# A change to a kernel

A Trainium2 kernel in raw Bass. Each change is traced through the code before it is run; then its result is given, and at the end why.

## The inputs

From the reference program:

~~~python
kernel_name = 'mk_prb_d1_jaxref_r4_a749c7'
~~~

The reference program's inputs, by name, type and shape:

~~~text
L0_attn_x: float32 [8, 512, 256]
L0_attn_Wq: float32 [256, 1024]
L0_attn_Wk: float32 [256, 1024]
L0_attn_Wv: float32 [256, 1024]
L0_attn_proj: float32 [64, 64]
L0_attn_Wo: float32 [1024, 256]
L0_attn_bo: float32 [256]
L0_ffn_g1: float32 [256]
L0_ffn_g2: float32 [256]
L0_ffn_wq: float32 [256, 256]
L0_ffn_wk: float32 [256, 64]
L0_ffn_wv: float32 [256, 64]
L0_ffn_wo: float32 [256, 256]
L0_ffn_gate: float32 [256, 4]
L0_ffn_w1: float32 [4, 256, 768]
L0_ffn_w2: float32 [4, 768, 256]
L0_ffn_w3: float32 [4, 256, 768]
~~~

## The kernel

This version passes the check below. Parts that the changes do not touch are left out, as marked.

~~~python
from contextlib import ExitStack
import concourse.bass as bass
from concourse import mybir
F32 = mybir.dt.float32
F32R = mybir.dt.float32r
BF16 = mybir.dt.bfloat16
ALU = mybir.AluOpType
ACT = mybir.ActivationFunctionType
AX = mybir.AxisListType.X
P = 128
B, S, D = 8, 512, 256
NJ = S // P
KT = D // P
LN_EPS = 1e-5
RMS_EPS = 1.1920928955078125e-07
LIN_EPS = 1e-6
NH, NKV, HD = 16, 4, 16
NU = NH // 2
NQ = NH // 4
PARTS_Q = ((0, 0), (16, 1), (48, 0))
PARTS_K = ((0, 0), (16, 0), (48, 1))
SHIFT_ROW = 32
P_OFF = (0, 512, 1024, 896)
# ... lines 24 to 30 stand in the diff
    def __init__(self, sem, per):
        self.sem, self.per, self.b, self.k = sem, per, 0, 0
    def start(self, b):
        self.b, self.k = b, 0
    def link(self, eng, ins):
        self.k += 1
        assert self.k <= self.per, "more steps than counted"
        ins.then_inc(self.sem, 1)
        eng.wait_ge(self.sem, self.b * self.per + self.k)
    def end(self):
        assert self.k == self.per, (self.k, self.per)
def first(b):
    return isinstance(b, int) and b == 0
def mm3(nc, out, lh, ll, rh, rl, start, stop):
    nc.tensor.matmul(out, lh, rh, start=start, stop=False)
    nc.tensor.matmul(out, lh, rl, start=False, stop=False)
    return nc.tensor.matmul(out, ll, rh, start=False, stop=stop)
def softmax_attention(nc, x, g1, wq, wk, wv, wo, ident_d, mask_d, cos_d, sin_d, qk_d, y2_d):
    x_v = x.rearrange("b (j p) d -> b p j d", p=P)
    y2_v = y2_d.rearrange("b (j p) d -> b p j d", p=P)
    qk_v = qk_d.rearrange("h (T p) t -> p T h t", p=P)
    with ExitStack() as ctx:
        def sb(name, shape, dt=F32):
            return ctx.enter_context(nc.sbuf_tensor(name, shape, dt))
        def sem(name):
            return ctx.enter_context(nc.semaphore(name))
        ident = sb("ident", [P, P])
# ... lines 58 to 60 left out
        cos = sb("cos", [P, S])
        sin = sb("sin", [P, S])
        g1c = sb("g1c", [P, KT])
        WQ, WK, WV = 2 * D, 4 * 64, NKV * HD
        wA = [sb(f"wA{i}", [P, KT, WQ + WK + WV], F32R) for i in range(2)]
        wO = [sb(f"wO{i}", [P, KT, D], F32R) for i in range(2)]
        zrow = sb("zrow", [2, 1, S])
        x_sb = sb("x_sb", [P, NJ, D])
# ... lines 69 to 74 left out
        mhalf = sb("mhalf", [P, 2 * NJ])
        xr = sb("xr", [P, NJ, D])
        xrT = [sb(f"xrT{i}", [P, KT, S], F32R) for i in range(2)]
        rc = sb("rc", [P, 3, S])
        rs = sb("rs", [P, 3, S])
# ... lines 80 to 89 left out
        oT = sb("oT", [P, 2, S])
# ... lines 91 to 94 left out
        ps = ctx.enter_context(nc.psum_tensor("ps", [P, 8, 512], F32))
        FRONT, MAXB, EXPB, PVB, TAILB = 0, 1, 4, 6, 7
        consts_loaded = sem("consts_loaded")
        weights_loaded = sem("weights_loaded")
        pool_prep = Steps(sem("pool_prep_step"), 1)
        dve_prep = Steps(sem("dve_prep_step"), 3)
        weights_ready = sem("weights_ready")
        zeros_ready = sem("zeros_ready")
        mask_turned = sem("mask_turned")
        x_loaded = sem("x_loaded")
# ... lines 105 to 107 left out
        ln_steps = Steps(sem("ln_step"), 6)
# ... lines 109 to 112 left out
        parts_steps = Steps(sem("parts_step"), 6)
# ... lines 114 to 125 left out
        ot_psum = sem("ot_psum")
        ot_recip = sem("ot_recip")
        ot_evac = sem("ot_evac")
# ... lines 129 to 184 left out
        def load_stacks(sp, f, e, par, half):
# ... lines 186 to 189 left out
            elif first(f):
                sp.wait_ge(zeros_ready, 1)
            if half == 0:
                sp.wait_ge(parts_stored, 16 * 3 * (f + 1))
            sp.dma_start(q[SHIFT_ROW:SHIFT_ROW + 65:64, us, :],
                         zrow[:].broadcast_to([2, NU // 2, S])).then_inc(stacked[half], 16)
            for a in range(2):
                for r, h in PARTS_Q:
                    src = qk_d[h, 0:NH * HD, :].rearrange("(u a c) t -> a c u t", a=2, c=HD)
                    sp.dma_start(q[64 * a + r:64 * a + r + HD, us, :], src[a][:, us, :]).then_inc(stacked[half], 16)
                for r, h in PARTS_K:
                    src = qk_d[h, NH * HD:(NH + NKV) * HD, :].rearrange("(g c) t -> c g t", c=HD)
                    sp.dma_start(k[64 * a + r:64 * a + r + HD, a, gs, :], src[:, gs, :]).then_inc(stacked[half], 16)
        def pe_part(pe, f, m, e, t, par):
            for what, n, k in order(f, m, e, t):
                if what == "front":
                    bank = ps[:, FRONT, :]
# ... lines 207 to 252 left out
                elif what == "exp":
# ... lines 254 to 258 left out
                    at = 0
# ... lines 260 to 333 left out
        def dve_part(dve, f, m, e, t, par):
# ... lines 335 to 339 left out
            for what, n, k in order(f, m, e, t):
                bank = ps[:, FRONT, :]
# ... lines 342 to 356 left out
                elif what == "rows":
# ... lines 358 to 360 left out
                    for j in range(NJ):
                        nc.vector.tensor_scalar(xr[:, j, :], x_sb[:, j, :], mv[:, j, 0:1], sc[:, j:j + 1],
                                                ALU.subtract, ALU.mult).then_inc(xr_ready, 1)
                elif what == "front":
                    if n < KT:
                        dve.wait_ge(front_hi, KT * f + n + 1)
                        nc.vector.tensor_tensor(xrT[1][:, n, :], bank, xrT[0][:, n, :].bitcast(F32),
                                                ALU.subtract).then_inc(front_evac, 1)
                    elif n < 8:
# ... lines 370 to 373 left out
                        nc.vector.tensor_tensor((rs if rot else rc)[:, T, :], bank, (sin if rot else cos)[:],
                                                ALU.mult).then_inc(front_evac, 1)
# ... lines 376 to 379 left out
                elif what == "max":
# ... lines 381 to 384 left out
                    src = ps[:, MAXB + i % 3, 0:w * len(heads)].rearrange("p (a k) -> p a k", k=w)
                    if len(heads) == 2:
                        dst = negm[:, j, n:n + NU + 1:NU]
                    else:
                        dst = negm[:, j, heads[0] * NU + n:heads[0] * NU + n + 1]
                    nc.vector.tensor_reduce(dst, src, AX, ALU.max, negate=True).then_inc(max_evac, 1)
# ... lines 391 to 395 left out
                elif what == "ot":
                    dve.wait_ge(ot_psum, NQ * e + n + 1)
                    o = ps[:, TAILB, :].rearrange("p (j s c) -> p j s c", j=NJ, s=4)
                    nc.vector.reciprocal(rsum[:], o[:, :, :, HD]).then_inc(ot_recip, 1)
                    dve.wait_ge(ot_recip, NQ * e + n + 1)
                    nc.vector.tensor_tensor(on2[:, :, n * 64:(n + 1) * 64].rearrange("p j (s c) -> p j s c", s=4),
                                            o[:, :, :, 0:HD], rsum[:].unsqueeze(3).broadcast_to([P, NJ, 4, HD]),
                                            ALU.mult).then_inc(ot_evac, 1)
                elif what == "tail":
                    if n < KT:
                        dve.wait_ge(tail_hi, KT * t + n + 1)
                        nc.vector.tensor_tensor(o2T[1][:, n, :], ps[:, TAILB, :], o2T[0][:, n, :].bitcast(F32),
                                                ALU.subtract).then_inc(tail_evac, 1)
# ... lines 409 to 415 left out
        def pool_part(pool, f, m, e, t, par):
            if f is None:
                return
            if not first(f):
                pool.wait_ge(xr_ready, NJ * f)
            pool.dma_start(x_sb[:], x_v[f]).then_inc(x_loaded, 16)
            pool.wait_ge(stats_ready, f + 1)
            nc.gpsimd.tensor_tensor(inv[:].rearrange("p a j -> p (a j)"), vin[:].rearrange("p a j -> p (a j)"),
                                    mhalf[:], ALU.pow).then_inc(roots_ready, 1)
            parts_steps.start(f)
            for T in range(3):
                pool.wait_ge(front_evac, NF * f + 2 * T + 4)
                if T == 0 and not first(f):
                    pool.wait_ge(parts_stored, 16 * 3 * f)
                parts_steps.link(pool, nc.gpsimd.tensor_tensor(qk[:, 0, T, :], rc[:, T, :], rs[:, T, :], ALU.add))
                parts_steps.link(pool, nc.gpsimd.tensor_tensor(rc[:, T, :], rc[:, T, :], rs[:, T, :], ALU.add))
                nc.gpsimd.tensor_tensor(qk[:, 1, T, :], rc[:, T, :], qk[:, 0, T, :].bitcast(F32),
                                        ALU.subtract).then_inc(parts_ready, 1)
            parts_steps.end()
# ... lines 435 to 448 left out
        def _(sp):
            sp.dma_start(ident[:], ident_d).then_inc(consts_loaded, 16)
# ... lines 451 to 455 left out
            sp.dma_start(raw[:, :, D:D + WV], wk.rearrange("(k p) n -> p k n", p=P)).then_inc(weights_loaded, 16)
            sp.dma_start(raw[:, :, D + WV:D + 2 * WV], wv.rearrange("(k p) n -> p k n", p=P)).then_inc(weights_loaded, 16)
            sp.dma_start(on2[:, 0:KT, :], wo.rearrange("(k p) n -> p k n", p=P)).then_inc(weights_loaded, 16)
            program(sp, sync_part)
            sp.wait_ge(y2_stored, 16 * B)
        @block.tensor
        def _(pe):
            pe.wait_ge(consts_loaded, 16 * 5)
            nc.tensor.transpose(ps[:, TAILB, 0:P], mask, ident[:]).then_inc(mask_turned, 1)
            pe.wait_ge(weights_ready, 2)
            pe.wait_ge(zeros_ready, 1)
# ... lines 467 to 471 left out
        def _(pool):
# ... lines 473 to 481 left out
            last.then_inc(zeros_ready, 1)
            program(pool, pool_part)
        @block.vector
        def _(dve):
# ... lines 486 to 499 left out
            for kt in range(KT):
# ... lines 501 to 504 left out
                for src, at, n in ((qv, D, D), (kv, WQ + P, WV), (kv, WQ + P + WV, WV)):
                    dst = hi[:, kt, at:at + n].rearrange("p (h c) -> p h c", c=HD)
                    nc.vector.tensor_scalar(dst[:, :, 0:8], src[:, :, 8:16], -1.0, None, ALU.mult)
                    nc.vector.tensor_copy(dst[:, :, 8:16], src[:, :, 0:8])
                for at in (WQ, WQ + WV):
                    nc.vector.tensor_copy(hi[:, kt, at:at + WV], raw[:, kt, D:D + WV])
            dve_prep.link(dve, nc.vector.tensor_copy(wO[0][:], on2[:, 0:KT, :]))
            for kt in range(KT):
                h32 = hi[:, kt, :].bitcast(F32)
                qv = raw[:, kt, 0:D].rearrange("p (h c) -> p h c", c=HD)
                kv = raw[:, kt, D:D + WV].rearrange("p (h c) -> p h c", c=HD)
                for src, at, n in ((raw[:, kt, 0:D], 0, D), (raw[:, kt, D:D + WV], WQ, WV),
                                   (raw[:, kt, D:D + WV], WQ + WV, WV), (raw[:, kt, D + WV:D + 2 * WV], WQ + WK, WV)):
                    nc.vector.tensor_tensor(lo[:, kt, at:at + n], src, h32[:, at:at + n], ALU.subtract)
                for src, at, n in ((qv, D, D), (kv, WQ + P, WV), (kv, WQ + P + WV, WV)):
                    dst = lo[:, kt, at:at + n].rearrange("p (h c) -> p h c", c=HD)
                    h = h32[:, at:at + n].rearrange("p (h c) -> p h c", c=HD)
                    nc.vector.scalar_tensor_tensor(out=dst[:, :, 0:8], in0=src[:, :, 8:16], scalar=-1.0, in1=h[:, :, 0:8],
                                                   op0=ALU.mult, op1=ALU.subtract)
                    nc.vector.tensor_tensor(dst[:, :, 8:16], src[:, :, 0:8], h[:, :, 8:16], ALU.subtract)
            dve_prep.link(dve, nc.vector.tensor_tensor(wO[1][:], on2[:, 0:KT, :], wO[0][:].bitcast(F32), ALU.subtract))
            dve.wait_ge(zeros_ready, 1)
# ... lines 527 to 532 left out
def linear_attention(nc, x, wq, wk, wv, proj, wo, bo, ident_d, y2_d, z_d, r1_d):
    def tiles(ap):
        return ap.rearrange("b (j p) d -> b p j d", p=P)
    x_v, y2_v, z_v, r1_v = map(tiles, (x, y2_d, z_d, r1_d))
    with ExitStack() as ctx:
        def sb(name, shape, dt=F32):
            return ctx.enter_context(nc.sbuf_tensor(name, shape, dt))
        def sem(name):
            return ctx.enter_context(nc.semaphore(name))
        ident = sb("ident2", [P, P])
        pblk = sb("pblk", [P, P])
        bob = sb("bob", [P, D])
        mhalf = sb("mhalf2", [P, NJ])
        WQ, WK, WV = ([sb(f"{n}{i}", [P, KT, INNER], F32R) for i in range(2)] for n in ("WQ", "WK", "WV"))
        WO = [sb(f"WO{i}", [P, NP_, D], F32R) for i in range(2)]
        x_sb = sb("x2_sb", [P, NJ, D])
        xn = sb("xn", [P, NJ, D])
        st = sb("st2", [P, NJ, 6])
        pad = sb("pad2", [P, 1])
        mv = sb("mv2", [P, NJ, 2])
        vin = sb("vin2", [P, NJ])
        inv = sb("inv2", [P, NJ])
        xb = sb("xb", [P, NJ, D])
# ... lines 556 to 570 stand in the diff
        turned = sem("w_turned")
        turned_copied = sem("w_turned_copied")
        folded = sem("w_folded")
        hi_made = sem("w_hi_made")
        lo_made = sem("w_lo_made")
        pool_lo_made = sem("w_pool_lo_made")
# ... lines 577 to 582 stand in the diff
        xn_ready = sem("xn_ready")
        r1_ready = sem("r1_ready")
        r1_stored = sem("r1_stored")
        xb_ready = sem("xb_ready")
        ring_psum = sem("ring_psum")
        t_hi = sem("t_hi")
# ... lines 589 to 607 stand in the diff
                eng.wait_ge(ring_evac_dve, NRD * base + KT + u + 1)
            elif u < 16 and u % 4 >= 2:
                eng.wait_ge(ring_evac_act, NRA * base + 2 * (u // 4) + u % 4 - 1)
            elif u < 16:
                eng.wait_ge(ring_evac_dve, NRD * base + KT + 2 * (u // 4) + u % 4 + 1)
            else:
                eng.wait_ge(ring_evac_dve, NRD * base + KT + 8 + (u - 16) + 1)
        def pe_turn(pe, n):
            for kt in range(KT):
                if not first(n):
                    ring_free(pe, n - 1, NR - KT + kt)
                if kt == 0:
                    pe.wait_ge(xn_ready, NJ * n + NJ)
# ... lines 621 to 626 stand in the diff
                j, w, half = u // 4, (WK, WK, WV, WV)[u % 4], u % 2
                ring_free(pe, b, u)
                for kt in range(KT):
                    l = [xnT[i][:, kt, j * P:(j + 1) * P] for i in range(2)]
# ... lines 631 to 695 stand in the diff
                nc.scalar.copy(xnT[0][:, kt, :], ps[:, RING + kt, :]).then_inc(t_hi, 1)
        def act_part(act, b, n):
            if not first(b):
                act.wait_ge(kv_psum, b)
# ... lines 700 to 732 stand in the diff
                last = nc.vector.bn_stats(st[:, j, :], x_sb[:, j, :])
            ln_steps.link(dve, last)
            nc.vector.memset(pad[:], 0.0)
            for j in range(NJ):
                last = nc.vector.bn_aggr(mv[:, j, :], st[:, j, :])
            ln_steps.link(dve, last)
# ... lines 739 to 750 stand in the diff
        def dve_turn(dve, n):
            for kt in range(KT):
# ... lines 753 to 758 stand in the diff
            for j in range(NJ):
                for h in range(2):
# ... lines 761 to 834 stand in the diff
            sp.dma_start(r1[:], y2_v[n]).then_inc(y2_loaded, 16)
        def sync_part(sp, b, n):
            sp.wait_ge(r1_ready, b + 1)
# ... lines 838 to 845 stand in the diff
                part(eng, b, b + 1)
            part(eng, B - 1, None)
        block = ctx.enter_context(nc.Block())
        @block.sync
        def _(sp):
            sp.dma_start(ident[:], ident_d).then_inc(consts_loaded, 16)
            sp.dma_start(bob[:], bo.rearrange("(a d) -> a d", a=1).broadcast_to([P, D])).then_inc(consts_loaded, 16)
            sp.wait_ge(pblk_zero, 1)
            for a in range(2):
# ... lines 855 to 866 stand in the diff
        def _(pe):
            pe.wait_ge(consts_loaded, 16 * 4)
            for i in range(2):
                pe.wait_ge(w_loaded, 16 * 4)
                for p in range(NP_):
                    for kt in range(KT):
                        c = p * D + kt * P
                        last = nc.tensor.transpose(ps[:, c // 512, c % 512:c % 512 + P],
                                                   kf[:, 2 * i + kt, p * P:(p + 1) * P], ident[:])
# ... lines 876 to 878 left out
                    pe.wait_ge(lo_made, 1)
                for kt in range(KT):
                    for p in range(NP_):
                        c = p * P
                        last = nc.tensor.matmul(ps[:, 4 + 2 * kt + c // 512, c % 512:c % 512 + P],
                                                qf[:, p // 2, (p % 2) * D + kt * P:(p % 2) * D + (kt + 1) * P], pblk[:],
# ... lines 885 to 900 stand in the diff
                if i:
                    act.wait_ge(folded, 1)
                nc.scalar.copy(qf[:, 0:4, :], ps[:, 0:4, :]).then_inc(turned_copied, 1)
                act.wait_ge(folded, i + 1)
                for kt in range(KT):
                    nc.scalar.copy(w[0][:, kt, :].rearrange("p (b n) -> p b n", b=2),
# ... lines 907 to 940 stand in the diff
                    last = nc.vector.tensor_tensor(w[1][:, kt, :].rearrange("p (b n) -> p b n", b=2),
                                                   ps[:, 4 + 2 * kt:6 + 2 * kt, :],
# ... lines 943 to 951 stand in the diff
    z_v, r1_v, out_v = map(tiles, (z_d, r1_d, out))
    with ExitStack() as ctx:
        def sb(name, shape, dt=F32):
            return ctx.enter_context(nc.sbuf_tensor(name, shape, dt))
        def sem(name):
            return ctx.enter_context(nc.semaphore(name))
        ident = sb("ident3", [P, P])
        g2c = sb("g2c", [P, KT])
        mhalf = sb("mhalf3", [P, NJ])
# ... lines 961 to 976 left out
        xfT = [sb(f"xfT{i}", [P, KT, S], F32R) for i in range(2)]
        NHR = 3
        hT = [sb(f"hT{i}", [P, NHR, S], F32R) for i in range(2)]
# ... lines 980 to 984 left out
        over = sb("over", [P, NJ, NE, NE])
        rank = sb("rank", [P, NJ, NE])
        comb = sb("comb", [P, NJ, NE])
        ps = ctx.enter_context(nc.psum_tensor("ps3", [P, 8, 512], F32))
        YB = 4
        consts_loaded = sem("consts3_loaded")
        w_loaded = [sem(f"w3_loaded{i}") for i in range(3)]
        hi_steps = Steps(sem("w3_hi"), 3 * NE)
        w_split = sem("w3_split")
        gate_steps0 = Steps(sem("gate_prep"), 2)
        zeros_ready = sem("zeros3_ready")
        r1_loaded = sem("r1_loaded")
        z_loaded = sem("z_loaded")
        n_steps = Steps(sem("norm3_step"), 3)
# ... lines 999 to 1006 left out
        gate_steps = Steps(sem("gate_step"), 10)
# ... lines 1008 to 1014 left out
        y_psum = sem("y3_psum")
        y_used = sem("y3_used")
        y_evac = sem("y3_evac")
# ... lines 1018 to 1035 left out
        def pe_part(pe, b, n):
# ... lines 1037 to 1049 left out
            def down(i):
                e, m = divmod(i, NM)
                pe.wait_ge(h_lo, NH_ * b + i + 1)
                if m == 0 and not (first(b) and e == 0):
                    pe.wait_ge(y_evac, NE * b + e)
# ... lines 1055 to 1068 left out
        def act_turn(act, n):
            for kt in range(KT):
                act.wait_ge(xt_psum, KT * n + kt + 1)
                nc.scalar.copy(xfT[0][:, kt, :], ps[:, kt, :]).then_inc(xt_hi, 1)
# ... lines 1073 to 1075 left out
        def act_part(act, b, n):
            for i in range(NH_ + 1):
# ... lines 1078 to 1084 left out
                if i:
# ... lines 1086 to 1091 left out
                    nc.scalar.copy(hT[0][:, k % NHR, :], h32[:, k % 2, :]).then_inc(h_hi, 1)
# ... lines 1093 to 1095 left out
        def dve_norm(dve, n):
            n_steps.start(n)
            dve.wait_ge(r1_loaded, 16 * (n + 1))
            for j in range(NJ):
                last = nc.vector.bn_stats(st[:, j, :], r1[:, j, :])
            n_steps.link(dve, last)
            nc.vector.memset(pad[:], 0.0)
            for j in range(NJ):
                last = nc.vector.bn_aggr(mv[:, j, :], st[:, j, :])
            n_steps.link(dve, last)
            mean, var = (mv[:, :, i:i + 1].rearrange("p j o -> p (j o)") for i in range(2))
            n_steps.link(dve, nc.vector.tensor_tensor(ms[:], mean, mean, ALU.mult))
            nc.vector.scalar_tensor_tensor(out=ms[:], in0=ms[:], scalar=RMS_EPS, in1=var,
                                           op0=ALU.add, op1=ALU.add).then_inc(ms_ready, 1)
            n_steps.end()
            dve.wait_ge(roots_ready, n + 1)
            if not first(n):
                dve.wait_ge(xt_psum, KT * n)
            for j in range(NJ):
                nc.vector.tensor_scalar(xf[:, j, :], r1[:, j, :], inv[:, j:j + 1], None, ALU.mult).then_inc(xf_ready, 1)
        def dve_turn(dve, n):
            for kt in range(KT):
                dve.wait_ge(xt_hi, KT * n + kt + 1)
                nc.vector.tensor_tensor(xfT[1][:, kt, :], ps[:, kt, :], xfT[0][:, kt, :].bitcast(F32),
                                        ALU.subtract).then_inc(xt_lo, 1)
        def dve_gate(dve, n):
# ... lines 1122 to 1128 left out
            nc.vector.tensor_tensor(lg[:], lg[:], wide(lmax[:]), ALU.subtract).then_inc(lmax_ready, 1)
# ... lines 1130 to 1179 left out
        def pool_norm(pool, n):
            pool.wait_ge(ms_ready, n + 1)
            nc.gpsimd.tensor_tensor(inv[:], ms[:], mhalf[:], ALU.pow).then_inc(roots_ready, 1)
        def pool_part(pool, b, n):
            if n is not None:
                pool_load(pool, n)
            for i in range(NH_):
                pool.wait_ge(h_hi, NH_ * b + i + 1)
                nc.gpsimd.tensor_tensor(hT[1][:, i % NHR, :], h32[:, i % 2, :], hT[0][:, i % NHR, :].bitcast(F32),
                                        ALU.subtract).then_inc(h_lo, 1)
                if i == 11 and n is not None:
                    pool_norm(pool, n)
            if n is not None:
                pool_acc(pool, n)
# ... lines 1194 to 1197 left out
        def pool_load(pool, n):
            if not first(n):
                pool.wait_ge(acc_ready, n)
                pool.wait_ge(xf_ready, NJ * n)
            pool.dma_start(r1, r1_v[n]).then_inc(r1_loaded, 16)
# ... lines 1203 to 1253 left out
        def _(dve):
# ... lines 1255 to 1263 left out
            for i, (e, k) in enumerate(CH):
                dve.wait_ge(w_loaded[i % 3], 16 * (i // 3 + 1))
                if k < 2:
                    w = (W1, W3)[k]
                    src = chunk(i).rearrange("p (k n) -> p k n", n=HID)
# ... lines 1269 to 1275 left out
                else:
                    src = chunk(i).rearrange("p (k n) -> p k n", n=D)
# ... lines 1278 to 1287 left out
def build(nc, t, out):
    qk_d = nc.dram_tensor("qk_scratch", (2, 3 * P, S), F32).ap()
    y2_d = nc.dram_tensor("y2_scratch", (B, S, D), F32).ap()
    z_d = nc.dram_tensor("z_scratch", (B, S, D), F32).ap()
    r1_d = nc.dram_tensor("r1_scratch", (B, S, D), F32).ap()
# ... lines 1293 to 1323 left out
~~~

## The check

Each version is built for the chip and then run in the instruction-level simulator with its race detector on. The run must end, and the outputs must be finite and agree with the reference within bounds. A version can fail by a data race, a semaphore race, a deadlock, NaN or inf, wrong values, a read of memory that it has not written, or a refusal by the build. The simulator fills memory that was never written with NaN and refuses most reads of bytes that still belong to an earlier tile.

## Change 1, to the kernel above

~~~diff
--- before.py
+++ after.py
@@ -24,7 +24,6 @@
 LH, LD = 16, 64
 INNER = LH * LD
 NP_ = LH // 2
-PW = 2 * LD + 2
 NE, HID = 4, 768
 NM = HID // P
 class Steps:
@@ -556,15 +555,19 @@
         r1 = sb("r1", [P, NJ, D])
         xnT = [sb(f"xnT{i}", [P, KT, S], F32R) for i in range(2)]
         kf = sb("kf", [P, NJ, INNER])
-        va = sb("va", [P, NJ, NP_, PW])
-        kvb = sb("kvb", [P, NP_, PW])
+        va = sb("va", [P, NJ, INNER])
+        blk = sb("blk", [P, P])
+        ones = sb("ones", [P, 1])
+        epsb = sb("epsb", [P, 1])
+        KV = [sb(f"KV{i}", [P, NP_, P], F32R) for i in range(2)]
+        KW = [sb(f"KW{i}", [P, NP_, D], F32R) for i in range(2)]
+        ksb = sb("ksb", [P, NP_, P])
         qf = sb("qf", [P, NP_, S])
-        den = sb("den", [P, NP_, 2])
-        rden = sb("rden", [P, NP_, 2])
-        on = sb("on", [P, 2, INNER])
-        oT = [sb(f"loT{i}", [P, 2, NP_, P], F32R) for i in range(2)]
+        NDN = 4
+        dn = sb("dn", [P, NDN, S])
+        QS = [sb(f"QS{i}", [P, NP_, S], F32R) for i in range(2)]
         ps = ctx.enter_context(nc.psum_tensor("ps2", [P, 8, 512], F32))
-        RING, OTB, KVB, YB = 0, 2, 4, 7
+        RING, KVB, DB, SUMB, YB = 0, 2, 4, 6, 7
         consts_loaded = sem("consts2_loaded")
         w_loaded = sem("w2_loaded")
         pblk_zero = sem("pblk_zero")
@@ -577,6 +580,7 @@
         zeros_ready = sem("zeros2_ready")
         x_loaded = sem("x2_loaded")
         y2_loaded = sem("y2_loaded")
+        xb_loaded = sem("xb_loaded")
         stats_ready = sem("stats2_ready")
         roots_ready = sem("roots2_ready")
         ln_steps = Steps(sem("ln2_step"), 2)
@@ -589,19 +593,25 @@
         ring_evac_dve = sem("ring_evac_dve")
         ring_evac_act = sem("ring_evac_act")
         kv_psum = sem("kv_psum")
-        kv_evac = sem("kv_evac")
-        num_psum = sem("num_psum")
-        num_steps = Steps(sem("num_step"), 2 * NJ)
-        num_evac = sem("num_evac")
-        ot_psum = sem("ot2_psum")
-        ot_hi = sem("ot2_hi")
-        ot_evac = sem("ot2_evac")
+        kv_hi = sem("kv_hi")
+        kv_lo = sem("kv_lo")
+        sums_psum = sem("sums_psum")
+        ksb_ready = sem("ksb_ready")
+        den_psum = sem("den_psum")
+        dn_ready = sem("dn_ready")
+        div_steps = Steps(sem("div_step"), NP_)
+        qs_ready = sem("qs_ready")
+        qs_hi = sem("qs_hi")
+        qs_lo = sem("qs_lo")
+        kw_psum = sem("kw_psum")
+        kw_hi = sem("kw_hi")
+        kw_lo = sem("kw_lo")
         y_psum = sem("y_psum")
         y_evac = sem("y_evac")
         z_stored = sem("z_stored")
         NR = 16 + NP_ + KT
         NRD, NRA = 8 + NP_ + KT, 8
-        NUM = [(KVB + i // 3, (i % 3) * PW) for i in range(NP_)]
+        NKW = NP_ // 2
         def ring_free(eng, base, u):
             u -= 2
             if u < 0:
@@ -621,6 +631,17 @@
                 for j in range(NJ):
                     last = nc.tensor.transpose(ps[:, RING + kt, j * P:(j + 1) * P], xn[:, j, kt * P:(kt + 1) * P], ident[:])
                 last.then_inc(ring_psum, 1)
+        def pe_out(pe, e, j):
+            if j == 0:
+                pe.wait_ge(qs_lo, NP_ * (e + 1))
+                pe.wait_ge(kw_lo, NKW * (e + 1))
+            elif j == 2:
+                pe.wait_ge(y_evac, 2 * e + 1)
+            for p in range(NP_):
+                l = [QS[i][:, p, j * P:(j + 1) * P] for i in range(2)]
+                last = mm3(nc, ps[:, YB, (j % 2) * D:(j % 2 + 1) * D], *l, KW[0][:, p, :], KW[1][:, p, :],
+                           p == 0, p == NP_ - 1)
+            last.then_inc(y_psum, 1)
         def pe_part(pe, b, n):
             pe.wait_ge(ring_evac_dve, NRD * b + KT)
             for u in range(16):
@@ -631,65 +652,56 @@
                     r = [w[i][:, kt, half * 512:(half + 1) * 512] for i in range(2)]
                     last = mm3(nc, ps[:, RING + u % 2, :], *l, *r, kt == 0, kt == KT - 1)
                 last.then_inc(ring_psum, 1)
-            pe.wait_ge(ring_evac_dve, NRD * b + KT + 8)
-            pe.wait_ge(ring_evac_act, NRA * (b + 1))
-            if not first(b):
-                pe.wait_ge(num_evac, NJ * b)
-            for p in range(NP_):
-                bank, at = NUM[p]
-                for j in range(NJ):
-                    last = nc.tensor.matmul(ps[:, bank, at:at + PW], kf[:, j, p * P:(p + 1) * P], va[:, j, p, :],
-                                            start=(j == 0), stop=(j == NJ - 1))
-            last.then_inc(kv_psum, 1)
-            for p in range(NP_):
-                u = 16 + p
-                ring_free(pe, b, u)
+                if u % 4 == 3 and not first(b):
+                    pe_out(pe, b - 1, j)
+            def query(p):
+                ring_free(pe, b, 16 + p)
                 for kt in range(KT):
                     l = [WQ[i][:, kt, p * P:(p + 1) * P] for i in range(2)]
-                    last = mm3(nc, ps[:, RING + u % 2, :], *l, xnT[0][:, kt, :], xnT[1][:, kt, :], kt == 0, kt == KT - 1)
+                    last = mm3(nc, ps[:, RING + p % 2, :], *l, xnT[0][:, kt, :], xnT[1][:, kt, :], kt == 0, kt == KT - 1)
                 last.then_inc(ring_psum, 1)
-            pe.wait_ge(kv_evac, b + 1)
-            pe.wait_ge(ring_evac_dve, NRD * b + KT + 8 + NP_)
-            def num(j):
-                if j:
-                    pe.wait_ge(num_evac, NJ * b + j)
-                for p in range(NP_):
-                    bank, at = NUM[p]
-                    last = nc.tensor.matmul(ps[:, bank, at:at + PW], qf[:, p, j * P:(j + 1) * P], kvb[:, p, :],
-                                            start=True, stop=True)
-                last.then_inc(num_psum, 1)
-            def turn(j):
-                pe.wait_ge(num_evac, NJ * b + j + 1)
-                for h in range(2):
-                    if not (first(b) and j == 0):
-                        pe.wait_ge(ot_evac, 2 * NJ * b + 2 * j + h - 1)
-                    for p in range(4):
-                        pp = 4 * h + p
-                        last = nc.tensor.transpose(ps[:, OTB + h, p * P:(p + 1) * P], on[:, j % 2, pp * P:(pp + 1) * P], ident[:])
-                    last.then_inc(ot_psum, 1)
-            def out(j):
-                pe.wait_ge(ot_evac, 2 * NJ * b + 2 * j + 2)
-                if j % 2 == 0 and not (first(b) and j == 0):
-                    pe.wait_ge(y_evac, 2 * b + j // 2)
-                for p in range(NP_):
-                    l = [oT[i][:, j % 2, p, :] for i in range(2)]
-                    last = mm3(nc, ps[:, YB, (j % 2) * D:(j % 2 + 1) * D], *l, WO[0][:, p, :], WO[1][:, p, :],
-                               p == 0, p == NP_ - 1)
-                last.then_inc(y_psum, 1)
-            num(0)
-            num(1)
-            turn(0)
-            out(0)
-            num(2)
-            turn(1)
-            out(1)
-            num(3)
-            turn(2)
-            out(2)
-            turn(3)
+            def den(p):
+                if p >= 2:
+                    pe.wait_ge(dn_ready, NP_ * b + p - 1)
+                elif not first(b):
+                    pe.wait_ge(kw_lo, NKW * b - 1 + p)
+                if p == 0:
+                    pe.wait_ge(ksb_ready, b + 1)
+                pe.wait_ge(ring_evac_dve, NRD * b + KT + 8 + p + 1)
+                nc.tensor.matmul(ps[:, DB + p % 2, :], ksb[:, p, :], qf[:, p, :], start=True, stop=True).then_inc(den_psum, 1)
+            query(0)
+            query(1)
+            pe.wait_ge(ring_evac_dve, NRD * b + KT + 8)
+            for p in range(NP_):
+                for j in range(NJ):
+                    last = nc.tensor.matmul(ps[:, SUMB, p:p + 1], kf[:, j, p * P:(p + 1) * P], ones[:],
+                                            start=(j == 0), stop=(j == NJ - 1))
+            last.then_inc(sums_psum, 1)
+            pe.wait_ge(ring_evac_act, NRA * (b + 1))
+            for p in range(NP_):
+                for j in range(NJ):
+                    last = nc.tensor.matmul(ps[:, KVB + p // 4, (p % 4) * P:(p % 4 + 1) * P], va[:, j, p * P:(p + 1) * P],
+                                            kf[:, j, p * P:(p + 1) * P], start=(j == 0), stop=(j == NJ - 1))
+            last.then_inc(kv_psum, 1)
+            for p in range(2, NP_):
+                query(p)
+                den(p - 2)
             if n is not None:
                 pe_turn(pe, n)
-            out(3)
+            den(NP_ - 2)
+            den(NP_ - 1)
+            for i in range(NKW):
+                if i == 0:
+                    pe.wait_ge(kv_lo, 2 * (b + 1))
+                if i < 2:
+                    pe.wait_ge(dn_ready, NP_ * (b + 1) - 1 + i)
+                else:
+                    pe.wait_ge(kw_lo, NKW * b + i - 1)
+                for a in range(2):
+                    p = 2 * i + a
+                    last = mm3(nc, ps[:, DB + i % 2, a * D:(a + 1) * D], KV[0][:, p, :], KV[1][:, p, :],
+                               WO[0][:, p, :], WO[1][:, p, :], True, True)
+                last.then_inc(kw_psum, 1)
         def act_turn(act, n):
             for kt in range(KT):
                 act.wait_ge(ring_psum, NR * n + kt + 1)
@@ -700,33 +712,43 @@
             for j in range(NJ):
                 for h in range(2):
                     act.wait_ge(ring_psum, NR * b + KT + 4 * j + 2 + h + 1)
-                    nc.scalar.copy(va[:, j, 4 * h:4 * h + 4, 0:P],
-                                   ps[:, RING + h, :].rearrange("p (q c) -> p q c", c=P)).then_inc(ring_evac_act, 1)
+                    nc.scalar.copy(va[:, j, h * 512:(h + 1) * 512], ps[:, RING + h, :]).then_inc(ring_evac_act, 1)
             act.wait_ge(kv_psum, b + 1)
-            if not first(b):
-                act.wait_ge(num_psum, NJ * b)
-            for bank in range(3):
-                m = min(3, NP_ - 3 * bank)
-                for a in range(2):
-                    r = slice(64 * a, 64 * a + 64)
-                    src = ps[r, KVB + bank, 0:m * PW].rearrange("p (q c) -> p q c", c=PW)
-                    dst = kvb[r, 3 * bank:3 * bank + m, :]
-                    nc.scalar.copy(dst[:, :, LD * a:LD * a + LD], src[:, :, LD * a:LD * a + LD])
-                    last = nc.scalar.copy(dst[:, :, P + a:P + a + 1], src[:, :, P + a:P + a + 1])
-            last.then_inc(kv_evac, 1)
-            for j in range(NJ):
-                for h in range(2):
-                    act.wait_ge(ot_psum, 2 * NJ * b + 2 * j + h + 1)
-                    if j < 2:
-                        if not first(b):
-                            act.wait_ge(y_psum, NJ * b - 2 + j + 1)
-                    else:
-                        act.wait_ge(y_psum, NJ * b + j - 1)
-                    nc.scalar.copy(oT[0][:, j % 2, 4 * h:4 * h + 4, :],
-                                   ps[:, OTB + h, :].rearrange("p (q c) -> p q c", c=P)).then_inc(ot_hi, 1)
+            for a in range(2):
+                nc.scalar.copy(diagonal(KV[0], a), ps_diagonal(a)).then_inc(kv_hi, 1)
+            def den(p):
+                act.wait_ge(den_psum, NP_ * b + p + 1)
+                if p >= NDN or not first(b):
+                    act.wait_ge(qs_lo, NP_ * b + p - NDN + 1)
+                nc.scalar.activation(dn[:, p % NDN, :], ps[:, DB + p % 2, :], ACT.Identity, bias=epsb[:]).then_inc(dn_ready, 1)
+            def high(p):
+                act.wait_ge(qs_ready, NP_ * b + p + 1)
+                nc.scalar.copy(QS[0][:, p, :], dn[:, p % NDN, :]).then_inc(qs_hi, 1)
+            def kw(i):
+                act.wait_ge(kw_psum, NKW * b + i + 1)
+                nc.scalar.copy(KW[0][:, 2 * i:2 * i + 2, :], ps[:, DB + i % 2, :].rearrange("p (a d) -> p a d", a=2)
+                               ).then_inc(kw_hi, 1)
+            den(0)
+            den(1)
+            for p in range(2, NP_ - 2):
+                high(p - 2)
+                den(p)
+            high(NP_ - 4)
             if n is not None:
                 act_turn(act, n)
-        def dve_norm(dve, n):
+            den(NP_ - 2)
+            high(NP_ - 3)
+            den(NP_ - 1)
+            high(NP_ - 2)
+            kw(0)
+            high(NP_ - 1)
+            for i in range(1, NKW):
+                kw(i)
+        def diagonal(t, a):
+            return t[64 * a:64 * a + 64, :, LD * a:LD * a + LD]
+        def ps_diagonal(a):
+            return ps[64 * a:64 * a + 64, KVB:KVB + 2, :].rearrange("p b (q c) -> p (b q) c", c=P)[:, :, LD * a:LD * a + LD]
+        def dve_stats(dve, n):
             ln_steps.start(n)
             dve.wait_ge(x_loaded, 16 * (n + 1))
             for j in range(NJ):
@@ -739,12 +761,14 @@
             nc.vector.tensor_scalar(vin[:], mv[:, :, 1:2].rearrange("p j o -> p (j o)"), LN_EPS, None,
                                     ALU.add).then_inc(stats_ready, 1)
             ln_steps.end()
+        def dve_xn(dve, n):
             dve.wait_ge(roots_ready, n + 1)
             if not first(n):
                 dve.wait_ge(ring_psum, NR * (n - 1) + KT)
             for j in range(NJ):
                 nc.vector.tensor_scalar(xn[:, j, :], x_sb[:, j, :], mv[:, j, 0:1], inv[:, j:j + 1],
                                         ALU.subtract, ALU.mult).then_inc(xn_ready, 1)
+        def dve_r1(dve, n):
             dve.wait_ge(xn_ready, NJ * (n + 1))
             dve.wait_ge(y2_loaded, 16 * (n + 1))
             nc.vector.tensor_tensor(r1[:], r1[:], xn[:], ALU.add).then_inc(r1_ready, 1)
@@ -753,6 +777,11 @@
                 dve.wait_ge(t_hi, KT * n + kt + 1)
                 nc.vector.tensor_tensor(xnT[1][:, kt, :], ps[:, RING + kt, :], xnT[0][:, kt, :].bitcast(F32),
                                         ALU.subtract).then_inc(ring_evac_dve, 1)
+        def dve_z(dve, e, i):
+            dve.wait_ge(y_psum, NJ * e + 2 * i + 2)
+            dve.wait_ge(xb_ready, e + 1)
+            nc.vector.tensor_tensor(xb[:, 2 * i:2 * i + 2, :], ps[:, YB, :].rearrange("p (j d) -> p j d", j=2),
+                                    xb[:, 2 * i:2 * i + 2, :], ALU.add).then_inc(y_evac, 1)
         def dve_part(dve, b, n):
             if not first(b):
                 dve.wait_ge(kv_psum, b)
@@ -761,74 +790,69 @@
                     dve.wait_ge(ring_psum, NR * b + KT + 4 * j + h + 1)
                     nc.vector.tensor_scalar(kf[:, j, h * 512:(h + 1) * 512], ps[:, RING + h, :], 0.0, LIN_EPS,
                                             ALU.max, ALU.add).then_inc(ring_evac_dve, 1)
-            if not first(b):
-                dve.wait_ge(num_psum, NJ * b)
-            for p in range(NP_):
+                if n is not None and j < 3:
+                    (dve_stats, dve_xn, dve_r1)[j](dve, n)
+                if j % 2 and not first(b):
+                    dve_z(dve, b - 1, j // 2)
+            def query(p):
+                if p == 0 and not first(b):
+                    dve.wait_ge(den_psum, NP_ * b)
                 dve.wait_ge(ring_psum, NR * b + KT + 16 + p + 1)
                 nc.vector.tensor_scalar(qf[:, p, :], ps[:, RING + p % 2, :], 0.0, LIN_EPS,
                                         ALU.max, ALU.add).then_inc(ring_evac_dve, 1)
-            if n is not None:
-                dve_norm(dve, n)
-            num_steps.start(b)
-            def num(j):
-                dve.wait_ge(num_psum, NJ * b + j + 1)
-                if j > 1:
-                    dve.wait_ge(ot_psum, 2 * NJ * b + 2 * (j - 1))
-                elif not first(b):
-                    dve.wait_ge(ot_psum, 2 * NJ * b - 2 * (1 - j))
-                for bank in range(3):
-                    m = min(3, NP_ - 3 * bank)
-                    src = ps[:, KVB + bank, 0:m * PW].rearrange("p (q c) -> p q c", c=PW)
-                    last = nc.vector.tensor_scalar(den[:, 3 * bank:3 * bank + m, :], src[:, :, P:PW], LIN_EPS, None, ALU.add)
-                num_steps.link(dve, last)
-                num_steps.link(dve, nc.vector.reciprocal(rden[:], den[:]))
-                for bank in range(3):
-                    m = min(3, NP_ - 3 * bank)
-                    src = ps[:, KVB + bank, 0:m * PW].rearrange("p (q c) -> p q c", c=PW)
-                    for a in range(2):
-                        dst = on[:, j % 2, :].rearrange("p (q a c) -> p q a c", a=2, c=LD)[:, 3 * bank:3 * bank + m, a, :]
-                        r = rden[:, 3 * bank:3 * bank + m, a:a + 1].broadcast_to([P, m, LD])
-                        last = nc.vector.tensor_tensor(dst, src[:, :, LD * a:LD * a + LD], r, ALU.mult)
-                last.then_inc(num_evac, 1)
-            def low(j):
-                for h in range(2):
-                    dve.wait_ge(ot_hi, 2 * NJ * b + 2 * j + h + 1)
-                    nc.vector.tensor_tensor(oT[1][:, j % 2, 4 * h:4 * h + 4, :],
-                                            ps[:, OTB + h, :].rearrange("p (q c) -> p q c", c=P),
-                                            oT[0][:, j % 2, 4 * h:4 * h + 4, :].bitcast(F32),
-                                            ALU.subtract).then_inc(ot_evac, 1)
-            def z(i):
-                dve.wait_ge(y_psum, NJ * b + 2 * i + 2)
-                dve.wait_ge(xb_ready, b + 1)
-                nc.vector.tensor_tensor(xb[:, 2 * i:2 * i + 2, :], ps[:, YB, :].rearrange("p (j d) -> p j d", j=2),
-                                        xb[:, 2 * i:2 * i + 2, :], ALU.add).then_inc(y_evac, 1)
-            num(0)
-            num(1)
-            low(0)
-            num(2)
-            low(1)
-            z(0)
-            num(3)
-            low(2)
-            low(3)
+            def over(p):
+                dve.wait_ge(dn_ready, NP_ * b + p + 1)
+                div_steps.link(dve, nc.vector.reciprocal(dn[:, p % NDN, :], dn[:, p % NDN, :]))
+            def scale(p):
+                nc.vector.tensor_tensor(dn[:, p % NDN, :], dn[:, p % NDN, :], qf[:, p, :], ALU.mult).then_inc(qs_ready, 1)
+            div_steps.start(b)
+            query(0)
+            query(1)
+            dve.wait_ge(sums_psum, b + 1)
+            nc.vector.tensor_tensor(ksb[:], blk[:].unsqueeze(1).broadcast_to([P, NP_, P]),
+                                    ps[:, SUMB, 0:NP_].unsqueeze(2).broadcast_to([P, NP_, P]), ALU.mult).then_inc(ksb_ready, 1)
+            for a in range(2):
+                dve.wait_ge(kv_hi, 2 * b + a + 1)
+                nc.vector.tensor_tensor(diagonal(KV[1], a), ps_diagonal(a), diagonal(KV[0], a).bitcast(F32),
+                                        ALU.subtract).then_inc(kv_lo, 1)
+            query(2)
+            for p in range(3, NP_):
+                query(p)
+                over(p - 3)
+                scale(p - 3)
+            over(NP_ - 3)
+            scale(NP_ - 3)
             if n is not None:
                 dve_turn(dve, n)
-            z(1)
-            num_steps.end()
+            for p in range(NP_ - 2, NP_):
+                over(p)
+                scale(p)
+            div_steps.end()
+            for i in range(NKW):
+                dve.wait_ge(kw_hi, NKW * b + i + 1)
+                nc.vector.tensor_tensor(KW[1][:, 2 * i:2 * i + 2, :], ps[:, DB + i % 2, :].rearrange("p (a d) -> p a d", a=2),
+                                        KW[0][:, 2 * i:2 * i + 2, :].bitcast(F32), ALU.subtract).then_inc(kw_lo, 1)
         def pool_norm(pool, n):
             pool.wait_ge(stats_ready, n + 1)
             nc.gpsimd.tensor_tensor(inv[:], vin[:], mhalf[:], ALU.pow).then_inc(roots_ready, 1)
         def pool_bias(pool, b):
-            if not first(b):
-                pool.wait_ge(z_stored, 16 * b)
-            pool.wait_ge(x_loaded, 16 * (b + 1))
-            nc.gpsimd.tensor_tensor(xb[:], x_sb[:], bob[:].unsqueeze(1).broadcast_to([P, NJ, D]),
+            pool.wait_ge(xb_loaded, 16 * (b + 1))
+            nc.gpsimd.tensor_tensor(xb[:], xb[:], bob[:].unsqueeze(1).broadcast_to([P, NJ, D]),
                                     ALU.add).then_inc(xb_ready, 1)
         def pool_load(pool, n):
             if not first(n):
-                pool.wait_ge(xb_ready, n)
                 pool.wait_ge(xn_ready, NJ * n)
             pool.dma_start(x_sb[:], x_v[n]).then_inc(x_loaded, 16)
+        def pool_part(pool, b, n):
+            if n is not None:
+                pool_load(pool, n)
+                pool_norm(pool, n)
+            for p in range(NP_):
+                pool.wait_ge(qs_hi, NP_ * b + p + 1)
+                nc.gpsimd.tensor_tensor(QS[1][:, p, :], dn[:, p % NDN, :], QS[0][:, p, :].bitcast(F32),
+                                        ALU.subtract).then_inc(qs_lo, 1)
+                if p == NP_ // 2:
+                    pool_bias(pool, b)
         def sync_load(sp, n):
             if not first(n):
                 sp.wait_ge(r1_stored, 16 * n)
@@ -838,8 +862,13 @@
             sp.dma_start(r1_v[b], r1[:]).then_inc(r1_stored, 16)
             if n is not None:
                 sync_load(sp, n)
-            sp.wait_ge(y_evac, 2 * (b + 1))
-            sp.dma_start(z_v[b], xb[:]).then_inc(z_stored, 16)
+            if not first(b):
+                sync_z(sp, b - 1)
+                sp.wait_ge(z_stored, 16 * b)
+            sp.dma_start(xb[:], x_v[b]).then_inc(xb_loaded, 16)
+        def sync_z(sp, e):
+            sp.wait_ge(y_evac, 2 * (e + 1))
+            sp.dma_start(z_v[e], xb[:]).then_inc(z_stored, 16)
         def program(eng, part):
             part(eng, 0, 1)
             with eng.Fori(1, B - 1) as b:
@@ -855,12 +884,13 @@
                 sp.dma_start(pblk[64 * a:64 * a + 64, 64 * a:64 * a + 64], proj).then_inc(consts_loaded, 16)
             for i, w in enumerate((wq, wk)):
                 sp.dma_start(kf[:, 2 * i:2 * i + 2, :], w.rearrange("(k p) n -> p k n", p=P)).then_inc(w_loaded, 16)
-            sp.dma_start(va[:, 0:2, :, :].rearrange("p j q c -> p (j q c)")[:, 0:KT * INNER].rearrange("p (k n) -> p k n", k=KT),
+            sp.dma_start(va[:, 0:KT, :],
                          wv.rearrange("(k p) n -> p k n", p=P)).then_inc(w_loaded, 16)
-            sp.dma_start(on[:].rearrange("p a n -> p (a n)").rearrange("p (k n) -> p k n", k=NP_),
+            sp.dma_start(dn[:].rearrange("p a n -> p (a n)").rearrange("p (k n) -> p k n", k=NP_),
                          wo.rearrange("(k p) n -> p k n", p=P)).then_inc(w_loaded, 16)
             sync_load(sp, 0)
             program(sp, sync_part)
+            sync_z(sp, B - 1)
             sp.wait_ge(z_stored, 16 * B)
             sp.wait_ge(r1_stored, 16 * B)
         @block.tensor
@@ -885,16 +915,17 @@
                                                 start=True, stop=True)
                 last.then_inc(folded, 1)
             pe.wait_ge(lo_made, 2)
-            pe.wait_ge(zeros_ready, 1)
+            pe.wait_ge(zeros_ready, 3)
             pe.wait_ge(pool_lo_made, 2)
             pe_turn(pe, 0)
             program(pe, pe_part)
+            for j in range(NJ):
+                pe_out(pe, B - 1, j)
         @block.scalar
         def _(act):
             act.wait_ge(w_loaded, 16 * 4)
-            nc.scalar.copy(WV[0][:], va[:, 0:2, :, :].rearrange("p j q c -> p (j q c)")[:, 0:KT * INNER]
-                           .rearrange("p (k n) -> p k n", k=KT)).then_inc(hi_made, 1)
-            nc.scalar.copy(WO[0][:], on[:].rearrange("p a n -> p (a n)").rearrange("p (k n) -> p k n", k=NP_)
+            nc.scalar.copy(WV[0][:], va[:, 0:KT, :]).then_inc(hi_made, 1)
+            nc.scalar.copy(WO[0][:], dn[:].rearrange("p a n -> p (a n)").rearrange("p (k n) -> p k n", k=NP_)
                            ).then_inc(hi_made, 1)
             for i, w in enumerate((WQ, WK)):
                 act.wait_ge(turned, i + 1)
@@ -907,34 +938,35 @@
                                    ps[:, 4 + 2 * kt:6 + 2 * kt, :]).then_inc(hi_made, 1)
             act.wait_ge(lo_made, 2)
             act.wait_ge(pool_lo_made, 2)
-            act.wait_ge(zeros_ready, 1)
+            act.wait_ge(zeros_ready, 3)
             act_turn(act, 0)
             program(act, act_part)
         @block.gpsimd
         def _(pool):
             nc.gpsimd.memset(pblk[:], 0.0).then_inc(pblk_zero, 1)
             nc.gpsimd.memset(mhalf[:], -0.5)
-            nc.gpsimd.memset(kvb[:], 0.0)
             pool.wait_ge(hi_made, 2)
-            nc.gpsimd.tensor_tensor(WO[1][:], on[:].rearrange("p a n -> p (a n)").rearrange("p (k n) -> p k n", k=NP_),
+            nc.gpsimd.tensor_tensor(WO[1][:], dn[:].rearrange("p a n -> p (a n)").rearrange("p (k n) -> p k n", k=NP_),
                                     WO[0][:].bitcast(F32), ALU.subtract).then_inc(pool_lo_made, 1)
-            nc.gpsimd.tensor_tensor(WV[1][:], va[:, 0:2, :, :].rearrange("p j q c -> p (j q c)")[:, 0:KT * INNER]
-                                    .rearrange("p (k n) -> p k n", k=KT), WV[0][:].bitcast(F32),
+            nc.gpsimd.tensor_tensor(WV[1][:], va[:, 0:KT, :], WV[0][:].bitcast(F32),
                                     ALU.subtract).then_inc(pool_lo_made, 1)
-            pool.wait_ge(pool_lo_made, 2)
-            nc.gpsimd.memset(va[:, :, :, P:PW].rearrange("p j q c -> p (j q) c"), 1.0).then_inc(zeros_ready, 1)
             pool_load(pool, 0)
             pool_norm(pool, 0)
             pool.wait_ge(consts_loaded, 16 * 4)
-            pool_bias(pool, 0)
-            def pool_part(pool, b, n):
-                if n is not None:
-                    pool_load(pool, n)
-                    pool_norm(pool, n)
-                    pool_bias(pool, n)
             program(pool, pool_part)
         @block.vector
         def _(dve):
+            nc.vector.memset(ones[:], 1.0)
+            nc.vector.memset(epsb[:], LIN_EPS)
+            nc.vector.memset(blk[:], 0.0).then_inc(zeros_ready, 1)
+            dve.wait_ge(zeros_ready, 1)
+            for i in range(2):
+                last = nc.vector.tensor_copy(KV[i][:], blk[:].unsqueeze(1).broadcast_to([P, NP_, P]))
+            last.then_inc(zeros_ready, 1)
+            dve.wait_ge(zeros_ready, 2)
+            for a in range(2):
+                last = nc.vector.memset(blk[64 * a:64 * a + 64, 64 * a:64 * a + 64], 1.0)
+            last.then_inc(zeros_ready, 1)
             for i, w in enumerate((WQ, WK)):
                 for kt in range(KT):
                     dve.wait_ge(hi_made, 2 + 2 * i + kt + 1)
@@ -943,9 +975,13 @@
                                                    w[0][:, kt, :].rearrange("p (b n) -> p b n", b=2).bitcast(F32),
                                                    ALU.subtract)
                 last.then_inc(lo_made, 1)
-            dve_norm(dve, 0)
+            dve_stats(dve, 0)
+            dve_xn(dve, 0)
+            dve_r1(dve, 0)
             dve_turn(dve, 0)
             program(dve, dve_part)
+            for i in range(2):
+                dve_z(dve, B - 1, i)
 def experts(nc, g2, gate, w1, w2, w3, ident_d, z_d, r1_d, out):
     def tiles(ap):
         return ap.rearrange("b (j p) d -> b p j d", p=P)
~~~

### Trace

1. Hunks, in order.
   - `PW` is dropped.
   - `va` is reshaped; `blk`, `ones`, `epsb`, `KV`, `KW`, `ksb`, `dn`, `QS` are new; `kvb`, `on`, `oT` go.
   - Banks become RING 0-1, KVB 2-3, DB 4-5, SUMB 6, YB 7.
   - New semaphores cover xb, kv, sums, den, qs and kw.
   - `pe_part`: output of item b-1 moves into item b's k/v loop; `sums`, `den` and `KW` matmuls are new.
   - `act_part`: diagonal copies, `den`, `high`, `kw`.
   - DVE: norm is split in three; `dve_z`, reciprocal and scale change.
   - Pool: in-place bias on `xb`, low part of QS.
   - Sync: `xb` load and delayed z store.
   - Prep: `dn` and flat `va` hold wo and wv; zeros come from DVE.

2. Space, in bytes per partition. ident 512, pblk 512, bob 1024 and mhalf 16 give 2064. WQ/WK/WV 49152 gives 51216; WO 16384 gives 67600. x_sb and xn 8192, small ones 164, xb 4096, r1 4096 give 84148. xnT 8192 gives 92340, kf 16384 gives 108724, va 16384 gives 125108. blk, ones and epsb 520 give 125628. KV 8192, KW 16384 and ksb 4096 give 154300. qf 16384, dn 8192 and QS 32768 give 211644. The Trainium skill's SBUF page gives 224 KiB less 16 KiB, about 212992. The margin is about 1,200 bytes; rounding the small tensors to 32 bytes costs about 132. It fits, though narrowly.

3. Algebra. `matmul(..., va, kf)` gives rows v, columns k. The diagonal blocks go to KV; `mm3(KV, WO)` gives k by D. `ksb = blk * sums` makes every row of a head block carry that head's denominator. `QS` is q over (den + LIN_EPS), laid k by token, and `mm3(QS, KW)` gives y. Off-diagonal KV must be zero: both KV tensors are copied from zero `blk` before `blk` receives ones, behind `zeros_ready` 1 and 2. Values agree with the old form.

4. New operands at first read. `ones` and `epsb` precede the incrementing `blk` memset on in-order DVE; PE and ACT wait `zeros_ready` 3. DVE reads `blk` for `ksb` after `sums_psum`, incremented by PE, which waited 3. `dn` holds 2048 floats, exactly wo's 8 x 256. ACT writes `dn` only after `pool_lo_made` 2, so wo is consumed; `va` likewise. Every writer precedes its first reader.

5. PSUM groups. KVB packs four groups per bank, each finished before the next start; a start clears bits, not data, by the Trainium skill's PSUM page. The same holds for SUMB columns, the two KW halves and the YB halves. Nothing loses a partial sum.

6. Ring counts. NR=26, NRD=18, NRA=8. `ring_free(16)` gives u=14: ACT count 8b+7, correct. `ring_free(18)` gives DVE 18b+11, query 0. The turn at 24 gives 17, query 6. DVE increments 8 kf, 8 queries, 2 turn, in that order. The counts match.

7. Could DB be overwritten early? `den(p)` for p=2 waits `dn_ready` 8b+1, which is den 0. For b=1, den 0 waits `kw_lo` 3, KW group 2 in bank 4; den 1 waits 4. KW group 0 waits `dn_ready` 8b+7 (den 6), group 1 waits 8b+8, group 2 waits `kw_lo` 4b+1. All are exact.

8. `dn` slots. ACT `den(4)` waits `qs_lo` 8b+1, slot 0's Pool read; `den(7)` waits 8b+4. At b=1, `den(0)` waits 5, item 4 of b=0. Reciprocal is linked before scale, 8 links against 8. Scale reads `qf` behind `dn_ready`, whose matmul waited that query. Slots are protected.

9. Reuse across items. `qf` and `ksb` rewrites follow `den_psum` 8b. `kf` and `va` follow `kv_psum` b. `KV[0]` is rewritten after `kv_psum` b+1, which follows the KW matmuls of b-1 on PE. `QS` and `KW` rewrites follow PE work issued after all `pe_out(b-1)`. SUMB and KVB reuse follows ring counts later than their earlier readers. YB at `pe_out(e,0)`: `qs_lo` 8(e+1) traces to DVE scale after `dve_z(e-1,1)`. At j=2 the wait is `y_evac` 2e+1.

10. Can ACT and DVE collide in banks 2-3? DVE waits `kv_hi` 2b+1 and reads partitions 0-63 while ACT may still read 64-127 of the same banks. The skill's PSUM page says different quadrants of one bank run clean. The sets are quadrants 0-1 against 2-3. This stands as legal, with some exposure to a coarser checker.

11. Deadlock, k/v loop at b=1. PE does u=0..3, `pe_out(0,0)`, u=4..7, `pe_out(0,1)`. DVE at j=1 runs `dve_xn`, then `dve_z(0,0)` needing `y_psum` 2, already issued. PE u=10 needs kf of j=2, after that z and before `dve_r1`. `dve_r1(2)` needs `y2_loaded` 48: sync stores r1 and reloads before `sync_z(0)`, so no cycle. `roots_ready` 3 needs Pool load and norm at the head of its part.

12. Deadlock, second half. PE alternates query p and den p-2. DVE `over(p-3)` follows query p. ACT runs den 0,1, then high 0, den 2, through high 3, den 5, high 4. DVE q7 needs PE query 7 after den 4, which needs `dn_ready` 3: ACT den 2 after high 0, after scale 0, after q3. That advances. `over(5)` needs den 5, issued after query 7, and high 3. ACT turn needs PE turn, which needs q6 and q7. After it den 6 needs `dn_ready` 5. The last groups: `kw(0)` follows high 6, DVE low follows scale 7, PE group 2 needs `kw_lo` 1. Pool at p=4 waits `xb_loaded` 16(b+1), whose sync chain needs `y_evac` 2b, done at j=3. No cycle appears.

13. `xb` chain and ends. Load b waits z store b-1; bias waits the load; z waits `xb_ready` e+1. After the loop PE runs `pe_out(7, 0..3)`, DVE both `dve_z`, sync `sync_z(7)`, then `z_stored` 128. `x_sb` is reloaded after `xn_ready`, its last reader; the former Pool reader is gone. The `inv` rewrite also sits behind that wait.

14. Operands. Pool touches only SBUF; ACT Identity takes a [P,1] bias; KV low has one PSUM input; F32R tensors are written by copies or subtractions into that type. Nothing illegal shows.

15. Riskiest are the `kv_hi` overlap, closed by disjoint quadrants, and the space margin of about 1.2 KB. No traced step fails, so the forecast is that the version passes.

Verdict before the run: it passes the check (chance of passing: 77 in 100).

### Result

The version failed with a data race.

~~~text
RaceCondition: Single-core race (core 0)
READ(mhalf2) without proper synchronization with prior op WRITE(mhalf2) which is Pool instruction #106, but this READ is only synchronized with Pool instructions through #105.
Prior Instruction I-8459 :  PL Memset out=[dt.float32@mhalf2_set:[[4, 128], [1, 4]]] mode=Const constant=3204448256 
Current Instruction I-8465 :  PL TensorTensor wait:S[stats2_ready]>=1 out=[dt.float32@inv2_set:[[4, 128], [1, 4]]] in=[dt.float32@vin2_set:[[4, 128], [1, 4]], dt.float32@mhalf2_set:[[4, 128], [1, 4]]] op=AluOpType.pow  update:S[roots2_ready]++1
~~~

## Trying a fix

The read is the Pool `pow` in `pool_norm(pool, 0)`, waiting only for `stats2_ready` 1; its `mhalf2` operand comes from Pool memset #106, `nc.gpsimd.memset(mhalf[:], -0.5)`, which increments nothing. Synchronization reaches only #105, likely the preceding `pblk` memset, whose `pblk_zero` sync waits for. `hi_made` and `stats_ready` come from ACT and DVE and prove nothing of #106. Before the change, `pool.wait_ge(pool_lo_made, 2)` stood between memset and `pow`; both counted increments are on later Pool subtractions, so it also covered `mhalf`. The change deleted that wait together with the `va` ones memset. A repair can make Pool wait for a completion at or after #106. Restoring the wait does so without a new semaphore. The new `ones`, `epsb` and `blk` reads are covered by `zeros_ready`.

~~~diff
--- before.py
+++ after.py
@@ -951,4 +951,5 @@
             nc.gpsimd.tensor_tensor(WV[1][:], va[:, 0:KT, :], WV[0][:].bitcast(F32),
                                     ALU.subtract).then_inc(pool_lo_made, 1)
+            pool.wait_ge(pool_lo_made, 2)
             pool_load(pool, 0)
             pool_norm(pool, 0)
~~~

Pool reaches its first `pow` only after both `pool_lo_made` increments, which follow the `mhalf` memset, and every later `pow` inherits that order. The wait needs only `hi_made` 2, already awaited, so no cycle arises; counts and space stay unchanged. The remaining risk is a second fault hidden by this early stop, chiefly the `kv_hi` overlap of ACT and DVE in banks 2-3 or a slot of `dn`. The recount found neither unsafe, so passing is likelier than not. Chance of passing: 80 in 100.

The patched version passed the check.

The run confirms that restoring `pool.wait_ge(pool_lo_made, 2)` removes the race and that the check finds no second fault behind it; the patched version was not run on a chip. The patch cures the fault with a real completion order. It gives up one overlap: `pool_load(pool, 0)` now waits for both subtractions. The wait could stand after that load, before `pool_norm(pool, 0)`. Naming `pblk` as the earlier memset stays marked likely.

## Why change 1 failed

The rule that decides the case is the one the message applies: a Pool read needs a wait or an explicit drain that orders it after an earlier Pool write of the same bytes, and issue order alone does not count.

A chip would probably not be harmed. Both tiles start at partition 0 and span 128 partitions, so each Q7 core reads what it wrote itself. The Trainium skill's GPSIMD page describes stale reads where a different core wrote. This was not run.

The trace in hindsight. The place no step visited is the deleted `pool.wait_ge(pool_lo_made, 2)`. Step 1 summed up the prep hunk as the new places of wo and wv and "zeros come from DVE", and did not list the wait that left with the memset. Step 4 checked first readers of the new and reshaped tensors only and closed with "Every writer precedes its first reader". That sentence is false by the check's rule, since it leaves out `mhalf`, whose line is unchanged but whose protection is not. Step 13 called the `x_sb` reload and the `inv` rewrite safe, and step 14 checked legality only, so neither asked how `mhalf` is ordered.

The printed code gave a sign: the helper call `parts_steps.link(pool, ...)` in the attention part makes Pool wait on its own instruction before a dependent one.

The space sum of step 2 (211644 bytes), the ring counts of step 6 and the waits of steps 7 and 8 hold on a recount. The `kv_hi` exposure in step 10 stands unchanged in the patched version, which passes.

To carry over. When a change removes a block with a same-engine wait, list every earlier write and read on that engine which the wait also covered, and find what now orders each later access that must follow one of them, even where the lines of both are unchanged.
